# A change to a kernel

A Trainium2 kernel in raw Bass. Each change is traced through the code before it is run; then its result is given, and at the end why.

## The inputs

From the reference program:

~~~python
kernel_name = 'mk_adaln_d1_jaxref_r4_c55e5d'
_drawn_inputs = setup_inputs
def setup_inputs(seed: int=0):
    np.random.seed(seed)
    _w = jnp.asarray
    def _L0_attn_setup():
        import jax, jax.numpy as jnp
        import numpy as np
        B, T = (4, 512)
        D_MODEL = 256
        N_HEADS = 8
        HEAD_DIM = 64
        KV_LRANK = 64
        def _orthogonalize_per_head(w):
            chunks = w.reshape(N_HEADS, HEAD_DIM, D_MODEL)
            def ns(m):
                A = m @ m.T
                Bm = 1.5 * jnp.eye(HEAD_DIM, dtype=m.dtype) - 0.5 * A
                return Bm @ m
            return jax.vmap(ns)(chunks).reshape(w.shape)
        key = jax.random.key(seed)
        ks = jax.random.split(key, 6)
        def lin(k, out_dim, in_dim):
            bound = 1.0 / np.sqrt(in_dim)
            return jax.random.uniform(k, (out_dim, in_dim), jnp.float32, -bound, bound)
        Wq = _orthogonalize_per_head(lin(ks[0], N_HEADS * HEAD_DIM, D_MODEL))
        return {'x': jax.random.normal(ks[1], (B, T, D_MODEL), jnp.float32), 'Wq': Wq, 'Wkv_down': lin(ks[2], KV_LRANK, D_MODEL), 'Wk_up': lin(ks[3], N_HEADS * HEAD_DIM, KV_LRANK), 'Wv_up': lin(ks[4], N_HEADS * HEAD_DIM, KV_LRANK), 'Wo': lin(ks[5], D_MODEL, N_HEADS * HEAD_DIM)}
    _L0_attn_in = _L0_attn_setup()
    def _L0_ffn_setup():
        import jax, jax.numpy as jnp
        import numpy as np
        R = 64
        key = jax.random.key(seed)
        k1, k2, k3 = jax.random.split(key, 3)
        B, S, D_IN, D_OUT = (8, 1024, 256, 256)
        x = jax.random.normal(k1, (B, S, D_IN), dtype=jnp.float32)
        weight = jax.random.normal(k2, (D_OUT, D_IN), dtype=jnp.float32) * (1.0 / np.sqrt(D_IN))
        disha = jax.random.normal(k3, (R, D_OUT), dtype=jnp.float32) * 0.01
        return {'x': x, 'weight': weight, 'disha': disha}
    _L0_ffn_in = _L0_ffn_setup()
    _L0_c = _w((lambda *s: np.random.randn(*s).astype(np.float32) * 0.05)(16, 256))
    _L0_wmod = _w((lambda *s: np.random.randn(*s).astype(np.float32) * 0.05)(256, 6 * 256) * 256 ** (-0.5))
    _d = {'L0_attn_x': _L0_attn_in['x'], 'L0_attn_Wq': _L0_attn_in['Wq'], 'L0_attn_Wkv_down': _L0_attn_in['Wkv_down'], 'L0_attn_Wk_up': _L0_attn_in['Wk_up'], 'L0_attn_Wv_up': _L0_attn_in['Wv_up'], 'L0_attn_Wo': _L0_attn_in['Wo'], 'L0_ffn_weight': _L0_ffn_in['weight'], 'L0_ffn_disha': _L0_ffn_in['disha'], 'L0_c': _L0_c, 'L0_wmod': _L0_wmod}
    _x0 = _d['L0_attn_x']
    _d['L0_attn_x'] = jax.random.normal(jax.random.fold_in(jax.random.key(seed), 1), (16, 1024, 256), dtype=_x0.dtype)
    del _x0
    return _d
def setup_inputs(seed=0):
    import zlib
    import numpy as np
    out = dict(_drawn_inputs(seed))
    spreads = {}
    factors = {'L0_attn_Wq': 8.0,
     'L0_attn_Wkv_down': 8.0,
     'L0_attn_Wk_up': 8.0,
     'L0_attn_Wv_up': 8.0,
     'L0_attn_Wo': 8.0,
     'L0_ffn_weight': 5.997,
     'L0_ffn_disha': 37.496}
    for name, (base, spread) in spreads.items():
        noise = np.random.default_rng([zlib.crc32(name.encode()), seed]).standard_normal(out[name].shape)
        drawn = base * np.exp(spread * noise) if base else spread * noise
        out[name] = jnp.asarray(drawn.astype(out[name].dtype))
    for name, factor in factors.items():
        out[name] = (out[name] * factor).astype(out[name].dtype)
    return out
~~~

## The kernel

This version passes the check below. Parts that the changes do not touch are left out, as marked.

~~~python
from contextlib import ExitStack
import concourse.bass as bass
from concourse import mybir
P = 128
ALU = mybir.AluOpType
ACT = mybir.ActivationFunctionType
AX_X = mybir.AxisListType.X
F32 = mybir.dt.float32
F32R = mybir.dt.float32r
B, T, D = 16, 1024, 256
H, HD, R = 8, 64, 64
PAIRS = H // 2
HALF = T // 2
NT = T // P
NF = D // P
STEPS = H * NT
SCALE = float(HD) ** -0.5
EPS = 1e-5
GATE_FLOOR = 0.25
CHUNKS = 4
CT = NT // CHUNKS
RING = 4
ADDS = NT - 1
GROUPS = STEPS // NT
SPREAD_LAG, RECIP_LAG, OUT_LAG, BACK_LAG, MIX_LAG = 1, 2, 2, 3, 4
MIXED = 2
MAX_LAG = 48
STATS_STEPS = (2, 2, 3, 4, 8, 8, 9, 9)
APPLY_STEPS = (6, 10)
GATE_STEPS = ((1, 13), (3, 16), (7, 17))
def step_of(kind, i):
    return {
        "norm_t": (10, 12, 14, 15)[i % 4],
        "latent": 15 + 2 * i,
        "values_t": 20 + 2 * i,
        "query": NT * (i + 2) + 2,
        "max_row": STEPS - 4 + NT * i,
        "denominator": NT * (i + 1) + 3,
        "mixed_hi": 18 + NT * i,
        "mixed_lo": 18 + NT * i,
        "out_proj": 24 + NT * i,
        "norm2_t": 30 + NT * i,
        "h2_split": 31 + NT * i,
        "ffn": 36 + NT * i,
    }[kind]
LAST = {
    "mixed_hi": (8, 8, 9, 10),
    "mixed_lo": (8, 8, 10, 11),
    "out_proj": (8, 9, 11, 14),
    "norm2_t": (10, 13, 16, 18),
    "h2_split": (11, 14, 16, 18),
    "ffn": (12, 15, 17, 19),
}
BANK_A = {"norm_t": (2 * NF, 1), "values_t": (2, 1), "max_row": (GROUPS, 1), "denominator": (GROUPS, 0), "norm2_t": (CHUNKS, -1)}
BANK_B = {"latent": (2, 1), "query": (2 * PAIRS, 1), "out_proj": (CHUNKS, -1), "ffn": (CHUNKS, -1)}
class Count:
    def __init__(self, i, per, base):
        self.i, self.per, self.base = i, per, base
    def __add__(self, k):
        if isinstance(k, Count):
            return Count(self.i, self.per + k.per, self.base + k.base)
        return Count(self.i, self.per, self.base + k)
    def __sub__(self, k):
        return self + -k
    def __mul__(self, k):
        return Count(self.i, self.per * k, self.base * k)
    __radd__, __rmul__ = __add__, __mul__
    def value(self):
        return self.i * self.per + self.base
def value(n):
    return n.value() if isinstance(n, Count) else n
class Slot:
    def __init__(self, c, par, has_n=True, has_c=True, has_o=True):
        self.c, self.n, self.o = c, c + 1, c - 1
        self.par = par
        self.has_n, self.has_c, self.has_o = has_n, has_c, has_o
        self.lists = [self._pieces(x) for x in (BANK_A, BANK_B)]
    def _batch(self, which):
        return {1: (self.n, self.has_n), 0: (self.c, self.has_c), -1: (self.o, self.has_o)}[which]
    def step(self, kind, i):
        if kind in LAST and not self.has_c:
            return LAST[kind][i]
        return step_of(kind, i)
    def _pieces(self, bank):
        found = []
        for rank, (kind, (count, which)) in enumerate(bank.items()):
            for i in range(count):
                s = self.step(kind, i)
                w = which
                if s >= STEPS:
                    s, w = s - STEPS, which - 1
                batch, there = self._batch(w)
                if there:
                    found.append((s, rank, kind, i, w))
        return sorted(found)
    def at(self, s):
        return [(kind, i, bank, self._batch(w)[0], w) for bank, pieces in enumerate(self.lists)
                for (t, _, kind, i, w) in pieces if t == s]
    def before(self, bank):
        if isinstance(self.c, int):
            return sum(len(flagged(c).lists[bank]) for c in range(-1, self.c))
        return (self.c - 1) * len(self.lists[bank]) + flagged(1).before(bank)
    def through(self, bank, kind, i):
        names = [(k, j) for (_, _, k, j, _) in self.lists[bank]]
        return self.before(bank) + names.index((kind, i))
    def max_bank(self, m, ps_max, ps_scores):
        return ps_scores if not self.has_c and self.has_n and m % 2 else ps_max
    def max_item(self, s):
        if s >= MAX_LAG:
            return (self.n, s - MAX_LAG) if self.has_n else None
        return (self.c, STEPS - MAX_LAG + s) if self.has_c else None
def flagged(c):
    return Slot(c, c % 2, has_n=c + 1 < B, has_c=0 <= c < B, has_o=c > 0)
def first(z):
    return isinstance(z.n, int) and z.n == 0
def run_slots(eng, body):
    for c in range(-1, B + 1):
        body(flagged(c))
def need(eng, sem, count):
    if isinstance(count, Count):
        assert count.base > 0, "a wait inside the loop is against zero at first"
    if isinstance(count, Count) or count > 0:
        eng.wait_ge(sem, value(count))
def need_alone(eng, sem, count):
    need(eng, sem, count)
    eng.nop(nofuse=True)
def adaln_block(nc, x, wq, wkv_down, wk_up, wv_up, wo, weight, disha, c, wmod, out):
    gates_dram = nc.dram_tensor("gates_scratch", [B, 2 * D], F32, kind="Internal").ap()
    recip_dram = nc.dram_tensor("recip_scratch", [2, T], F32, kind="Internal").ap()
    with ExitStack() as ctx:
        def sb(name, shape, dt=F32):
            return ctx.enter_context(nc.sbuf_tensor(name, shape, dt))
        def psum(name, shape):
            return ctx.enter_context(nc.psum_tensor(name, shape, F32))
        def sem(name):
            return ctx.enter_context(nc.semaphore(name))
        ps_scores = psum("ps_score", [P, T])
        ps_max = psum("ps_max", [P, T])
        ps_mix = [psum(f"ps_mix{i}", [P, HALF]) for i in range(2)]
        ps_side = [psum("ps_side_a", [P, HALF]), psum("ps_side_b", [P, HALF])]
        ps_a, ps_b = ps_side
        ps_score = [ps_scores[:, i * HALF:(i + 1) * HALF] for i in range(2)]
        ident = sb("ident", [P, P])
        ones_cols = sb("ones_cols", [P, R])
        ones_row = sb("ones_row", [NT, P], F32R)
        minus_half = sb("minus_half", [P, NT])
        w_in_hi = sb("w_in_hi", [P, NF, H * R + P], F32R)
        w_in_lo = sb("w_in_lo", [P, NF, H * R + P], F32R)
        w_out = sb("w_out", [P, PAIRS, D])
        w_ffn = sb("w_ffn", [P, NF, D])
        mod_cols = sb("mod_cols", [P, B, 8])
        w_out_gated = sb("w_out_gated", [P, PAIRS, D])
        w_out_hi = sb("w_out_hi", [P, PAIRS, D], F32R)
        w_out_lo = sb("w_out_lo", [P, PAIRS, D], F32R)
        w_ffn_hi = sb("w_ffn_hi", [P, NF, D], F32R)
        w_ffn_lo = sb("w_ffn_lo", [P, NF, D], F32R)
        mod1 = sb("mod1", [P, 4])
# ... lines 158 to 170 left out
        query_m = sb("query_m", [P, 2, T], F32R)
        neg_max = sb("neg_max", [P, STEPS])
        max_row = [sb(f"max_row{i}", [NT, P], F32R) for i in range(2)]
        probs = sb("probs", [P, RING, T])
# ... lines 175 to 179 left out
        mixed = [sb(f"mixed{i}", [P, PAIRS, T]) for i in range(2)]
        mixed_hi = sb("mixed_hi", [P, PAIRS, CT * P], F32R)
        mixed_lo = sb("mixed_lo", [P, PAIRS, CT * P], F32R)
        x_mid = [sb(f"x_mid{i}", [P, CT, D]) for i in range(CHUNKS)]
        stats2 = [sb(f"stats2_{i}", [P, CT, 6]) for i in range(2)]
# ... lines 185 to 207 left out
        def mixed_parts(z, i):
            if not z.has_c and i % 2:
                return [query_m[:, j, :].rearrange("p (k n) -> p k n", k=PAIRS) for j in range(2)]
            return mixed_hi[:, :, :], mixed_lo[:, :, :]
        def group_queries(g):
            p, half = divmod(g, 2)
            return query[:, 2 * p:2 * p + 2, half * HALF:(half + 1) * HALF]
        def normed2(z, g):
            if not z.has_c and g % 2:
                return values[0][:, :, :].rearrange("p k n -> p (k n)").rearrange("p (j d) -> p j d", j=CT)
            return x_norm2[:, :, :]
# ... lines 219 to 256 left out
        h2_hi_done = sem("h2_hi_done")
        h2_split = sem("h2_split")
        query_hi_done = sem("query_hi_done")
        key_hi_done = sem("key_hi_done")
# ... lines 261 to 278 left out
        def _(sp):
# ... lines 280 to 294 left out
            def slot(z):
                for s in range(STEPS):
                    if s == 0 and z.has_n:
                        if not first(z):
                            need_alone(sp, a_full, z.before(0))
                            sp.dma_start(x_in[:, :, :], x_v[value(z.n)]).then_inc(x_loaded, 16)
                        else:
                            sp.wait_ge(gate_steps, 3 + CHUNKS)
                            for g in range(CHUNKS):
# ... lines 304 to 314 left out
                    if z.has_n and s == step_of("latent", 1) + 2:
                        need_alone(sp, b_drained, z.through(1, "latent", 1) + 1)
                        sp.dma_start(key_lo[1 - z.par][P - 1:P, :].bitcast(F32), ones_row[:, :].bitcast(F32)).then_inc(key_row_set, 16)
                    for j in range(GROUPS):
                        copy, row = STEPS + NT * (j - 1) + 1, step_of("max_row", j) + 1
                        late = row >= STEPS
                        b, there = (z.c, z.has_c) if late else (z.n, z.has_n)
                        if s == copy % STEPS and there:
                            need_alone(sp, scores_ready, 2 * NT * (GROUPS * b + j - 1))
                            if j == 0:
# ... lines 325 to 329 left out
                            sp.dma_start(query_m[:, j % 2, :].rearrange("p (h n) -> p h n", h=2).bitcast(F32),
                                         group_queries(j).bitcast(F32)).then_inc(query_m_copied, 16)
                        if s == row % STEPS and there:
                            need_alone(sp, a_drained, z.through(0, "max_row", j) + 1)
                            need_alone(sp, query_m_copied, 16 * (GROUPS * b + j + 1))
                            need_alone(sp, max_row_set, 16 * (GROUPS * b + j))
                            sp.dma_start(query_m[P - 1:P, j % 2, :].bitcast(F32),
                                         max_row[j % 2][:, :].bitcast(F32)).then_inc(max_row_set, 16)
                    for kind, i, bank, b, w in z.at(s - SPREAD_LAG):
                        if kind == "denominator":
                            need_alone(sp, a_drained, z.through(bank, kind, i) + 1)
                            need_alone(sp, recips_done, GROUPS * b + i)
                            for j in range(2):
                                sp.dma_start(denoms[j * R:(j + 1) * R, :], prob_total[j * R:j * R + 1, :]).then_inc(denoms_spread, 16)
                    for kind, i, bank, b, w in z.at(s - OUT_LAG):
                        if kind == "denominator":
                            need_alone(sp, recips_done, GROUPS * b + i + 1)
                            need_alone(sp, recips_back, 32 * (GROUPS * b + i - 1))
                            sp.dma_start(recip_dram[i % 2:i % 2 + 1, :], denoms_r[:, :]).then_inc(recips_out, 16)
                    for kind, i, bank, b, w in z.at(s - BACK_LAG):
                        if kind == "denominator":
                            need_alone(sp, recips_out, 16 * (GROUPS * b + i + 1))
# ... lines 352 to 354 left out
                    for g in range(CHUNKS):
                        if z.has_o and s == z.step("ffn", g) + 1:
                            need_alone(sp, b_drained, z.through(1, "ffn", g) + 1)
                            sp.dma_start(out_v[value(z.o)][:, g * CT:(g + 1) * CT, :], x_mid[g][:, :, :]).then_inc(out_stored[g], 16)
            run_slots(sp, slot)
# ... lines 360 to 362 left out
        def _(pe):
# ... lines 364 to 389 left out
            for h in range(H):
                rows = slice((h % 2) * HD, (h % 2) * HD + HD)
                bank = fold_out[2 * (h % 2) + h // 4]
                p = h // 2
                nc.tensor.matmul(bank[(h % 2) * R:(h % 2) * R + R, (p % 2) * D:(p % 2 + 1) * D],
                                 s_wv[rows, p, :], s_wo_t[rows, p, :], start=True, stop=True)
            for k in range(NF):
# ... lines 397 to 408 left out
            def project(side, rows, cols):
                products = [(w, h, f) for f in range(NF) for w, h in ((w_in_hi, h_hi), (w_in_hi, h_lo), (w_in_lo, h_hi))]
                for j, (w, h, f) in enumerate(products):
                    last = nc.tensor.matmul(side[:, :], w[:, f, rows], h[:, f, cols],
                                            start=(j == 0), stop=(j == len(products) - 1))
                return last
            def mix(z, s):
                g, k = divmod(s, NT)
                par = z.par
                if k == 0:
                    need(pe, group_mixed, GROUPS * z.c + g - 1)
                for j in range(2):
                    last = nc.tensor.matmul(ps_mix[g % 2][j * R:j * R + R, :], values[par][:, k, :],
                                     probs[:, s % RING, j * HALF:(j + 1) * HALF],
                                     start=(k == 0), stop=(k == NT - 1))
                if k == NT - 1:
                    last.then_inc(group_done, 1)
            def scores(z, s):
                g, k = divmod(s, NT)
                if z.has_c:
                    if k == 0:
                        need(pe, max_row_set, 16 * (GROUPS * z.c + g + 1))
                    if s == 0:
                        need(pe, key_row_set, 16 * (z.c + 1))
                        if isinstance(z.c, int) and z.c == 0:
                            pe.wait_ge(maxima_done, STEPS - MAX_LAG)
                    for j in range(2):
                        need(pe, exps_done, 2 * (STEPS * z.c + s) - 1 + j)
                        nc.tensor.matmul(ps_score[j], key_hi[z.par][:, k * P:(k + 1) * P],
                                         group_queries(g)[:, j, :], start=True, stop=False)
                        nc.tensor.matmul(ps_score[j], key_lo[z.par][:, k * P:(k + 1) * P],
                                         query_m[:, g % 2, j * HALF:(j + 1) * HALF],
                                         start=False, stop=True).then_inc(scores_ready, 1)
            def maximum(z, s):
                item = z.max_item(s)
                if item:
                    b, m = item
                    gm, unit = divmod(m, NT)
                    hm, qt = 2 * (gm // 2) + unit // 4, 4 * (gm % 2) + unit % 4
                    kpar = (1 - z.par) if s >= MAX_LAG else z.par
                    if m % (2 * NT) == 0:
                        made = ("query", gm + 1)
                        here = made in [p[2:4] for p in z.lists[1] if (p[4] == 0) == (s < MAX_LAG)]
                        need(pe, b_drained, z.through(1, *made) + 1 if here else z.before(1))
                    need(pe, maxima_done, STEPS * b + m - (0 if z.has_c else 1))
                    bank = z.max_bank(m, ps_max, ps_scores)
                    for half in range(2):
                        last = nc.tensor.matmul(bank[:, half * HALF:(half + 1) * HALF],
                                                query[:, hm, qt * P:(qt + 1) * P],
                                                key_hi[kpar][:, half * HALF:(half + 1) * HALF],
                                                start=True, stop=True)
                    last.then_inc(max_scores_ready, 1)
            def side_work(z, s, denominators):
                for kind, i, bank, b, w in z.at(s):
                    if (kind == "denominator") != denominators:
                        continue
                    count = z.through(bank, kind, i)
                    side = ps_side[bank]
                    if kind == "norm_t":
                        half, f = divmod(i, NF)
# ... lines 469 to 492 left out
                    elif kind == "max_row":
                        need(pe, maxima_done, STEPS * b + NT * (i + 1))
                        need(pe, a_drained, count)
                        last = nc.tensor.transpose(side[0:NT, 0:P], neg_max[:, NT * i:NT * (i + 1)], ident[:, :])
                    elif kind == "denominator":
                        need(pe, adds_done, ADDS * (GROUPS * b + i + 1))
                        need(pe, a_drained, count)
                        for j in range(2):
                            last = nc.tensor.matmul(side[j * R:(j + 1) * R, :], ones_cols[:, :],
                                                    prob_sum[i % 2][:, j * HALF:(j + 1) * HALF], start=True, stop=True)
                    elif kind == "out_proj":
                        if i == 0:
                            need(pe, w_out_split, b + 1)
# ... lines 506 to 510 left out
                        for j in range(CT):
                            for q, (mp, wp, p) in enumerate(products):
                                last = nc.tensor.matmul(side[:, j * D:(j + 1) * D], mp[:, p, j * P:(j + 1) * P],
                                                        wp[:, p, :], start=(q == 0), stop=(q == len(products) - 1))
                    elif kind == "norm2_t":
                        need(pe, x_normed2, NT * b + CT * (i + 1))
                        need(pe, a_drained, count)
                        for f in range(NF):
                            for j in range(CT):
                                last = nc.tensor.transpose(side[:, (f * CT + j) * P:(f * CT + j + 1) * P],
                                                           normed2(z, i)[:, j, f * P:(f + 1) * P], ident[:, :])
                    elif kind == "ffn":
                        need(pe, h2_split, CHUNKS * b + i + 1)
                        if i == 0:
                            need(pe, w_ffn_split, b + 1)
# ... lines 526 to 528 left out
                        for j in range(CT):
                            for q, (hp, wp, f) in enumerate(products):
                                last = nc.tensor.matmul(side[:, j * D:(j + 1) * D], hp[:, f, j * P:(j + 1) * P],
                                                        wp[:, f, :], start=(q == 0), stop=(q == len(products) - 1))
                    last.then_inc(full[bank], 1)
            def mixes(z, s):
                if s == 1 and z.has_o:
                    if not z.has_c:
                        need(pe, exps_done, 2 * STEPS * z.c)
                    zo = Slot(z.o, 1 - z.par)
                    for t in range(STEPS - MIXED, STEPS):
                        mix(zo, t)
                if s > 1 and z.has_c and s % MIXED == 1:
                    if s == MIXED + 1:
                        need(pe, a_drained, values_drained(z))
                    for t in range(s - MIXED - 1, s - 1):
                        mix(z, t)
            def slot(z):
                for s in range(STEPS):
                    scores(z, s)
                    maximum(z, s)
                    if s % MIXED == 1:
                        mixes(z, s)
                        side_work(z, s, denominators=True)
                    side_work(z, s, denominators=False)
            def values_drained(z):
                before = flagged(z.c - 1) if isinstance(z.c, int) else Slot(z.c - 1, 1 - z.par)
                if not isinstance(z.c, int):
                    names = [(kind, i) for (_, _, kind, i, _) in before.lists[0]]
                    return z.before(0) - (len(names) - names.index(("values_t", 1)) - 1)
                return before.through(0, "values_t", 1) + 1
            run_slots(pe, slot)
        @block.scalar
        def _(act):
            act.wait_ge(c_loaded, 32)
            nc.scalar.activation(s_silu[:, 0, :, :], s_c, ACT.Exp, scale=-1.0).then_inc(exp_c_made, 1)
            def split_h2(z, g):
                need(act, a_drained, z.through(0, "norm2_t", g) + 1)
                need(act, b_full, z.through(1, "ffn", g - 1) + 1 if g else z.before(1))
                nc.scalar.activation(h2_hi[:, :, :], h2_t[:, :, :], ACT.Copy).then_inc(h2_hi_done, 1)
            act.wait_ge(fold_a_kept, 8)
            nc.scalar.activation(w_in_hi[:, :, :], s_w_in, ACT.Copy).then_inc(w_hi_done, 1)
            def slot(z):
                for s in range(STEPS):
                    if z.has_c:
                        old = s - RING
                        go, ko = divmod(old, NT)
                        need(act, adds_done, ADDS * (GROUPS * z.c + go) + max(ko, 1))
                        for half in range(2):
                            need(act, scores_ready, 2 * (STEPS * z.c + s) + half + 1)
                            nc.scalar.activation(probs[:, s % RING, half * HALF:(half + 1) * HALF], ps_score[half],
                                                 ACT.Exp, scale=SCALE).then_inc(exps_done, 1)
# ... lines 581 to 584 left out
                    for g in range(CHUNKS):
                        if z.has_o and z.has_c and s == z.step("h2_split", g):
                            split_h2(z, g)
                    for g in range(CHUNKS):
                        if z.has_o and s == z.step("mixed_hi", g):
                            if g == 0:
                                need(act, group_mixed, GROUPS * (z.o + 1))
                            old = g - 1 if z.has_c else g - 2
                            need(act, b_full, z.through(1, "out_proj", old) + 1 if old >= 0 else z.before(1))
                            nc.scalar.activation(mixed_parts(z, g)[0], mixed[1 - z.par][:, :, g * CT * P:(g + 1) * CT * P],
                                                 ACT.Copy).then_inc(mixed_hi_done, 1)
                    for kind, i, bank, b, w in z.at(s):
                        count = z.through(bank, kind, i)
                        if kind == "query":
                            need(act, b_full, count + 1)
# ... lines 600 to 603 left out
                        elif kind == "latent":
                            need(act, b_full, count + 1)
                            cols = slice(i * HALF, (i + 1) * HALF)
                            nc.scalar.activation(key_hi[1 - z.par][:, cols], ps_b[:, :], ACT.Copy).then_inc(key_hi_done, 1)
                            nc.scalar.activation(latent_t[:, cols], ps_b[:, :], ACT.Copy).then_inc(key_hi_done, 1)
                        elif kind == "norm_t":
# ... lines 610 to 618 left out
                        elif kind == "values_t":
                            need(act, a_full, count + 1)
                            nc.scalar.activation(values[1 - z.par][:, 4 * i:4 * i + 4, :],
                                                 ps_a[:, :].rearrange("p (t n) -> p t n", t=4)[:, :, 0:R],
                                                 ACT.Copy).then_inc(a_drained, 1)
                        elif kind == "denominator":
                            need(act, a_full, count + 1)
                            need(act, group_mixed, GROUPS * b + i)
                            nc.scalar.activation(prob_total[:, :], ps_a[:, :], ACT.Copy).then_inc(a_drained, 1)
                        elif kind == "norm2_t":
                            if i == 0:
                                need(act, mod2_set, b + 1)
# ... lines 631 to 643 left out
        def _(pool):
# ... lines 645 to 651 left out
            def inverse_root(moments, rstd, steps, count):
                nc.gpsimd.tensor_scalar(rstd[:, 0, :], moments[:, :, 1], EPS, None, ALU.add).then_inc(steps, 1)
                nc.gpsimd.tensor_scalar(rstd[:, 2, :], moments[:, :, 0], -1.0, None, ALU.mult).then_inc(steps, 1)
                need(pool, steps, count + 2)
                n = rstd.shape[2]
                nc.gpsimd.tensor_tensor(out=rstd[:, 1, :], in0=rstd[:, 0, :], in1=minus_half[:, 0:n], op=ALU.pow).then_inc(steps, 1)
                need_alone(pool, steps, count + 3)
            def add_probs(z, s):
                g, k = divmod(s, NT)
                if k == 0:
                    return
                done = ADDS * (GROUPS * z.c + g) + k - 1
                total = prob_sum[g % 2]
                need(pool, exps_done, 2 * (STEPS * z.c + s + 1))
                if k > 1:
                    need(pool, adds_done, done)
                before = probs[:, (s - 1) % RING, :] if k == 1 else total[:, :]
                nc.gpsimd.tensor_tensor(out=total[:, :], in0=before, in1=probs[:, s % RING, :], op=ALU.add).then_inc(adds_done, 1)
            def slot(z):
                for s in range(STEPS):
                    if s == 0 and z.has_o:
                        add_probs(Slot(z.o, 1 - z.par), STEPS - 1)
                    if s > 0 and z.has_c:
                        add_probs(z, s - 1)
                    if s == 0:
                        if z.has_o:
                            need(pool, a_drained, z.before(0))
                            nc.gpsimd.tensor_copy(mod2[:, :], mod_cols[:, bass.ds(value(z.o), 1), 4:8].rearrange("p b k -> p (b k)")).then_inc(mod2_set, 1)
                    if s in APPLY_STEPS and z.has_n:
                        half = APPLY_STEPS.index(s)
                        tiles = slice(half * NT // 2, (half + 1) * NT // 2)
                        need_alone(pool, stats1_steps, 2 * NT * z.n + NT * (half + 1))
                        inverse_root(moments1[:, tiles, :], rstd1[:, :, tiles], rstd1_steps, 3 * (2 * z.n + half))
                        for t in range(NT)[tiles]:
                            nc.gpsimd.tensor_scalar(x_in[:, t, :], x_in[:, t, :], rstd1[:, 2, t:t + 1], rstd1[:, 1, t:t + 1],
                                                    ALU.add, ALU.mult).then_inc(x_normed, 1)
                    if s == APPLY_STEPS[-1] and z.has_n:
                        need(pool, a_drained, z.before(0))
                        if first(z):
                            pool.wait_ge(fold_b_kept, 10)
                        nc.gpsimd.tensor_copy(mod1[:, :], mod_cols[:, bass.ds(value(z.n), 1), 0:4].rearrange("p b k -> p (b k)")).then_inc(mod1_set, 1)
                    if s == GATE_STEPS[0][z.has_c] and z.has_o:
                        need(pool, gates_loaded, 16 * (z.o + 1))
                        need(pool, b_full, z.before(1))
                        nc.gpsimd.tensor_tensor(out=w_out_gated[:, :, :], in0=w_out[:, :, :],
                                                in1=gates[:, 0:1, :].broadcast_to([P, PAIRS, D]), op=ALU.mult).then_inc(gated, 1)
                        nc.gpsimd.tensor_tensor(out=w_ffn_gated[:, :, :], in0=w_ffn[:, :, :],
                                                in1=gates[:, 1:2, :].broadcast_to([P, NF, D]), op=ALU.mult).then_inc(gated, 1)
                    for g in range(CHUNKS):
                        if z.has_o and s == z.step("out_proj", g) + 2:
                            need_alone(pool, stats2_steps, 2 * (NT * z.o + CT * (g + 1)))
                            inverse_root(moments2[g % 2], rstd2[g % 2], rstd2_steps, 3 * (CHUNKS * z.o + g))
                            for j in range(CT):
                                nc.gpsimd.tensor_scalar(normed2(z, g)[:, j, :], x_mid[g][:, j, :], rstd2[g % 2][:, 2, j:j + 1],
                                                        rstd2[g % 2][:, 1, j:j + 1], ALU.add, ALU.mult).then_inc(x_normed2, 1)
            run_slots(pool, slot)
        @block.vector
        def _(dve):
            def statistics(n, t):
                if t == 0:
                    need(dve, x_loaded, 16 * (n + 1))
                nc.vector.bn_stats(stats1[:, t, :], x_in[:, t, :]).then_inc(stats1_steps, 1)
                need_alone(dve, stats1_steps, 2 * (NT * n + t) + 1)
                nc.vector.bn_aggr(moments1[:, t, :], stats1[:, t, :]).then_inc(stats1_steps, 1)
            dve.wait_ge(exp_c_made, 1)
            nc.vector.tensor_scalar(s_silu[:, 1, :, :], s_silu[:, 0, :, :], 1.0, None, ALU.add).then_inc(silu_steps, 1)
            dve.wait_ge(silu_steps, 1)
            nc.vector.reciprocal(s_silu[:, 0, :, :], s_silu[:, 1, :, :]).then_inc(silu_steps, 1)
            dve.wait_ge(silu_steps, 2)
            nc.vector.tensor_tensor(s_silu[:, 2, :, :], s_silu[:, 0, :, :], s_c, ALU.mult).then_inc(silu_steps, 1)
            for t in range(NT):
                statistics(0, t)
            dve.wait_ge(fold_a, 1)
            fold_out = [ps_score[0], ps_score[1], ps_mix[0], ps_mix[1]]
            for f in range(NF):
                for j in range(2):
                    nc.vector.tensor_copy(w_query[:, f, :].rearrange("p (k j n) -> p k j n", k=PAIRS, j=2)[:, :, j, :],
                                          fold_out[2 * f + j][:, 0:PAIRS * R].rearrange("p (k n) -> p k n", k=PAIRS)).then_inc(fold_a_kept, 1)
            for k in range(NF):
                nc.vector.tensor_copy(s_wo_t[:, :, k * P:(k + 1) * P],
                                      ps_max[:, k * HALF:(k + 1) * HALF].rearrange("p (q n) -> p q n", q=PAIRS)).then_inc(fold_a_kept, 1)
            for j in range(2):
                nc.vector.tensor_copy(w_latent[:, :, j * R:(j + 1) * R],
                                      ps_a[:, 0:NF * R].rearrange("p (f n) -> p f n", f=NF)).then_inc(fold_a_kept, 1)
            dve.wait_ge(fold_a, 2)
            sign, size = s_gate[0], s_gate[1]
            raw = ps_b[0:B, :].rearrange("p (j n) -> p j n", j=2)
            nc.vector.tensor_scalar(sign, raw, 0.0, 2.0, ALU.is_ge, ALU.mult).then_inc(fold_a_kept, 1)
            dve.wait_ge(fold_a_kept, 9)
            nc.vector.tensor_scalar(sign, sign, -1.0, None, ALU.add).then_inc(gate_steps, 1)
            dve.wait_ge(gate_steps, 1)
            nc.vector.tensor_tensor(size, raw, sign, ALU.mult).then_inc(gate_steps, 1)
            dve.wait_ge(gate_steps, 2)
            nc.vector.tensor_scalar(size, size, GATE_FLOOR, None, ALU.max).then_inc(gate_steps, 1)
            dve.wait_ge(gate_steps, 3)
            for g in range(CHUNKS):
                j, cols = g // 2, slice(g % 2 * P, (g % 2 + 1) * P)
                nc.vector.tensor_tensor(s_gate[g][:, j, cols], size[:, j, cols], sign[:, j, cols], ALU.mult).then_inc(gate_steps, 1)
            dve.wait_ge(fold_b, 1)
            for j in range(2):
                for k in range(2):
                    nc.vector.tensor_copy(w_out[j * R:(j + 1) * R, 2 * k:2 * k + 2, :],
                                          fold_out[2 * j + k][j * R:(j + 1) * R, :].rearrange("p (q n) -> p q n", q=2)).then_inc(fold_b_kept, 1)
            for k in range(NF):
                nc.vector.tensor_tensor(w_ffn[:, k, :], ps_max[:, k * HALF:k * HALF + D], s_disha, ALU.add).then_inc(fold_b_kept, 1)
            cols = ps_a[:, 0:8 * B].rearrange("p (j b) -> p b j", b=B)
            for j in range(2):
                nc.vector.tensor_scalar(mod_cols[:, :, 4 * j:4 * j + 4], cols[:, :, 4 * j:4 * j + 4], 0.0, None, ALU.add).then_inc(fold_b_kept, 1)
            dve.wait_ge(fold_b_kept, 8)
            for j in range(2):
                nc.vector.tensor_scalar(mod_cols[:, :, 4 * j:4 * j + 2], mod_cols[:, :, 4 * j:4 * j + 2], 1.0, None, ALU.add).then_inc(fold_b_kept, 1)
            def divide(z, s):
                for kind, i, bank, b, w in z.at(s - RECIP_LAG):
                    if kind == "denominator":
                        need(dve, denoms_spread, 32 * (GROUPS * b + i + 1))
                        need(dve, recips_out, 16 * (GROUPS * b + i))
                        nc.vector.reciprocal(denoms_r[:, :], denoms[:, :]).then_inc(recips_done, 1)
                for kind, i, bank, b, w in z.at(s - MIX_LAG):
                    if kind == "denominator":
                        need(dve, recips_back, 32 * (GROUPS * b + i + 1))
                        need(dve, group_done, GROUPS * b + i + 1)
                        mpar = z.par if w == 0 else 1 - z.par
                        p, half = divmod(i, 2)
                        nc.vector.tensor_tensor(mixed[mpar][:, p, half * HALF:(half + 1) * HALF], ps_mix[i % 2][:, :],
                                                recip[:, :], ALU.mult).then_inc(group_mixed, 1)
            dve.wait_ge(w_hi_done, 1)
            nc.vector.tensor_tensor(w_in_lo[:, :, :], s_w_in, w_in_hi[:, :, :].bitcast(F32), ALU.subtract).then_inc(w_split, 1)
            def slot(z):
                for s in range(STEPS):
                    item = z.max_item(s)
                    if item:
                        b, m = item
                        need(dve, max_scores_ready, STEPS * b + m + 1)
                        nc.vector.tensor_reduce(neg_max[:, m:m + 1], z.max_bank(m, ps_max, ps_scores)[:, :], AX_X, ALU.max, negate=True).then_inc(maxima_done, 1)
                    divide(z, s)
                    if s == GATE_STEPS[2][z.has_c] and z.has_o:
                        need(dve, w_out_hi_done, z.o + 1)
                        nc.vector.tensor_tensor(w_out_lo[:, :, :], w_out_gated[:, :, :], w_out_hi[:, :, :].bitcast(F32),
                                                ALU.subtract).then_inc(w_out_split, 1)
                        need(dve, w_ffn_hi_done, z.o + 1)
                        nc.vector.tensor_tensor(w_ffn_lo[:, :, :], w_ffn_gated, w_ffn_hi[:, :, :].bitcast(F32),
                                                ALU.subtract).then_inc(w_ffn_split, 1)
                    for g in range(CHUNKS):
                        if z.has_o and s == z.step("mixed_lo", g):
                            need(dve, mixed_hi_done, CHUNKS * z.o + g + 1)
                            hi, lo = mixed_parts(z, g)
                            nc.vector.tensor_tensor(lo, mixed[1 - z.par][:, :, g * CT * P:(g + 1) * CT * P],
                                                    hi.bitcast(F32), ALU.subtract).then_inc(mixed_split, 1)
                    for kind, i, bank, b, w in z.at(s - 1):
                        if kind == "norm_t":
                            need(dve, h_hi_done, 2 * NF * b + i + 1)
                            need(dve, a_drained, z.through(bank, kind, i) + 1)
                            half, f = divmod(i, NF)
                            cols = slice(half * HALF, (half + 1) * HALF)
                            nc.vector.tensor_tensor(h_lo[:, f, cols], h_whole[:, i % 2, :], h_hi[:, f, cols].bitcast(F32),
                                                    ALU.subtract).then_inc(h_split, 1)
                    for t in range(NT):
                        if z.has_n and not first(z) and s == STATS_STEPS[t]:
                            statistics(z.n, t)
                    for g in range(CHUNKS):
                        if z.has_o and s == z.step("h2_split", g):
                            need(dve, h2_hi_done, CHUNKS * z.o + g + 1)
                            nc.vector.tensor_tensor(h2_lo[:, :, :], h2_t[:, :, :], h2_hi[:, :, :].bitcast(F32),
                                                    ALU.subtract).then_inc(h2_split, 1)
                    for kind, i, bank, b, w in z.at(s):
                        if bank == 0:
                            continue
                        count = z.through(bank, kind, i)
                        if kind == "query":
                            need(dve, query_hi_done, 4 * PAIRS * b + 2 * (i + 1))
                            p, half = divmod(i, 2)
                            cols = slice(half * HALF, (half + 1) * HALF)
                            for j in range(2):
                                last = nc.vector.tensor_tensor(query[R:P, 2 * p + j, cols], ps_b[j * R:(j + 1) * R, :],
                                                               query[0:R, 2 * p + j, cols].bitcast(F32), ALU.subtract)
                            last.then_inc(b_drained, 1)
                        elif kind == "latent":
                            need(dve, key_hi_done, 4 * b + 2 * (i + 1))
                            cols = slice(i * HALF, (i + 1) * HALF)
                            nc.vector.tensor_tensor(key_lo[1 - z.par][:, cols], ps_b[:, :],
                                                    key_hi[1 - z.par][:, cols].bitcast(F32), ALU.subtract).then_inc(b_drained, 1)
                        elif kind == "out_proj":
                            need(dve, b_full, count + 1)
                            need(dve, x_mid_loaded[i], 16 * (b + 1))
                            nc.vector.tensor_tensor(x_mid[i][:, :, :], ps_b[:, :].rearrange("p (j d) -> p j d", j=CT),
                                                    x_mid[i][:, :, :], ALU.add).then_inc(b_drained, 1)
                            need(dve, b_drained, count + 1)
                            for j in range(CT):
                                nc.vector.bn_stats(stats2[i % 2][:, j, :], x_mid[i][:, j, :]).then_inc(stats2_steps, 1)
                            need_alone(dve, stats2_steps, 2 * (NT * b + CT * i) + CT)
                            for j in range(CT):
                                nc.vector.bn_aggr(moments2[i % 2][:, j, :], stats2[i % 2][:, j, :]).then_inc(stats2_steps, 1)
                        elif kind == "ffn":
                            need(dve, b_full, count + 1)
                            nc.vector.tensor_tensor(x_mid[i][:, :, :], ps_b[:, :].rearrange("p (j d) -> p j d", j=CT),
                                                    x_mid[i][:, :, :], ALU.add).then_inc(b_drained, 1)
            run_slots(dve, slot)
_INS = ['L0_attn_x', 'L0_attn_Wq', 'L0_attn_Wkv_down', 'L0_attn_Wk_up', 'L0_attn_Wv_up', 'L0_attn_Wo',
        'L0_ffn_weight', 'L0_ffn_disha', 'L0_c', 'L0_wmod']
_OUTS = [((B, T, D), 'float32')]
def kernel(**inputs):
    import numpy as _np
    import concourse.bacc as _bacc
    from concourse import mybir as _mybir
    from concourse.bass_utils import run_bass_kernel_spmd as _run
    nc = _bacc.Bacc("TRN2", target_bir_lowering=False, num_devices=1)
    arrays, args = {}, []
    for name in _INS:
        a = _np.ascontiguousarray(inputs[name])
        arrays[f"in_{name}_dram"] = a
        args.append(nc.dram_tensor(f"in_{name}_dram", a.shape, _mybir.dt.from_np(a.dtype), kind="ExternalInput").ap())
    for i, (shape, dtype) in enumerate(_OUTS):
        dt = _mybir.dt.from_np(_np.dtype(dtype))
        args.append(nc.dram_tensor(f"out_{i}_dram", shape, dt, kind="ExternalOutput").ap())
    adaln_block(nc, *args)
    r = _run(nc, [arrays], core_ids=[0])
    got = tuple(r.results[0][f"out_{i}_dram"] for i in range(len(_OUTS)))
    return got[0]
~~~

## The check

Each version is built for the chip and then run in the instruction-level simulator with its race detector on. The run must end, and the outputs must be finite and agree with the reference within bounds. A version can fail by a data race, a semaphore race, a deadlock, NaN or inf, wrong values, a read of memory that it has not written, or a refusal by the build. The simulator fills memory that was never written with NaN and refuses most reads of bytes that still belong to an earlier tile. The race detector takes semaphore waits and drains, with what follows from them, as order. Queue order serves between TensorE's matmuls and transposes, except in the row-tile case below; on another engine it does not order a compute instruction's write after an earlier compute instruction's read, whatever the distance. It also counts as data races, when nothing orders them, two engines on one PSUM bank and 32-partition quadrant, reads included; two matmuls from different row tiles of one tiling mode into one bank and quadrant; and two Pool instructions in which different Q7 cores both read or both write the same 16 partitions, the cores being counted from each operand's start partition. A wait on an engine's compute instruction covers its earlier compute instructions. Most reads of SBUF or PSUM bytes last written under another tensor's name are refused, padding included.

## Change 1, to the kernel above

~~~diff
--- before.py
+++ after.py
@@ -22,7 +22,7 @@
 RING = 4
 ADDS = NT - 1
 GROUPS = STEPS // NT
-SPREAD_LAG, RECIP_LAG, OUT_LAG, BACK_LAG, MIX_LAG = 1, 2, 2, 3, 4
+SPREAD_LAG, RECIP_LAG, OUT_LAG, BACK_LAG, MIX_LAG = 1, 2, 2, 3, 6
 MIXED = 2
 MAX_LAG = 48
 STATS_STEPS = (2, 2, 3, 4, 8, 8, 9, 9)
@@ -45,7 +45,7 @@
     }[kind]
 LAST = {
     "mixed_hi": (8, 8, 9, 10),
-    "mixed_lo": (8, 8, 10, 11),
+    "mixed_lo": (9, 9, 10, 11),
     "out_proj": (8, 9, 11, 14),
     "norm2_t": (10, 13, 16, 18),
     "h2_split": (11, 14, 16, 18),
@@ -766,11 +766,12 @@
                         need(dve, denoms_spread, 32 * (GROUPS * b + i + 1))
                         need(dve, recips_out, 16 * (GROUPS * b + i))
                         nc.vector.reciprocal(denoms_r[:, :], denoms[:, :]).then_inc(recips_done, 1)
-                for kind, i, bank, b, w in z.at(s - MIX_LAG):
+                zb = z if s >= MIX_LAG else flagged(z.c - 1)
+                for kind, i, bank, b, w in zb.at((s - MIX_LAG) % STEPS):
                     if kind == "denominator":
                         need(dve, recips_back, 32 * (GROUPS * b + i + 1))
                         need(dve, group_done, GROUPS * b + i + 1)
-                        mpar = z.par if w == 0 else 1 - z.par
+                        mpar = zb.par if w == 0 else 1 - zb.par
                         p, half = divmod(i, 2)
                         nc.vector.tensor_tensor(mixed[mpar][:, p, half * HALF:(half + 1) * HALF], ps_mix[i % 2][:, :],
                                                 recip[:, :], ALU.mult).then_inc(group_mixed, 1)
~~~

### Trace

1. Hunks in order.
 - `MIX_LAG` goes from 4 to 6. It moves the DVE multiply that reads `ps_mix` and `recip`, writes `mixed`, and increments `group_mixed`.
 - `LAST["mixed_lo"]` goes from (8, 8, 10, 11) to (9, 9, 10, 11). It moves the DVE split that writes `mixed_parts(z, g)[1]` and increments `mixed_split` in the last slot.
 - `divide` takes its items from `zb.at((s - MIX_LAG) % STEPS)`, where `zb` is the previous slot for s < 6, and `mpar` comes from `zb.par`.

2. Where do the multiplies land? `denominator` is at 8(i+1)+3: 11, 19, ..., 59 for i = 0..6 with w = 0. For i = 7 it is 67, which becomes step 3 of the next slot with w = -1. Adding 6 gives 17, 25, ..., 57 for i = 0..5, then 65 for i = 6, and 9 in the next slot for i = 7. Step 65 is step 1 of the next slot: s = 1 gives (1-6)%64 = 59 with `zb = flagged(z.c - 1)`, so i = 6 is found there. No group is lost or doubled, and the order stays i = 6, then 7.

3. Is `flagged(-2)` harmful at z.c = -1? It has has_c and has_o false, so `_pieces` drops every denominator, and only that kind is used. At z.c = 0, `flagged(-1)` likewise yields none. At z.c = 16, `flagged(15)` gives b = 15 and par 1, so i = 6 goes to `mixed[1]`. At s = 9 there, z.par = 0 and w = -1 also give `mixed[1]`. Parity is right.

4. Does a middle slot still flow? PE `mix` at t = 0 runs at s = 3 and waits `group_mixed` 8c-1, which i = 6 of the old batch supplies at DVE s = 1. Group 1 (t = 8) runs at s = 11 and waits 8c, supplied at DVE s = 9. Group 2 at s = 19 waits 8c+1, supplied at s = 17. ACT's denominator copy at s = 11 waits 8b, from s = 9; at s = 3 it waits 8b+7, from s = 1. `mixed_hi` at s = 18 waits 8(z.o+1), complete at s = 9. Every supplier sits earlier, and those same counts protect `ps_mix`. The DMA that refills `recip` is in lines 352 to 354, which are left out.

5. The last slot, c = 16, has_c false. `step` now uses `LAST`. ACT reaches `mixed_hi` g = 0 at s = 8 and waits `need(act, group_mixed, GROUPS * (z.o + 1))`, 128. The 128th increment is i = 7 of batch 15, at DVE s = 9. Moving `mixed_lo` to 9 puts it behind `divide(z, s)` in the same DVE step, so that pair alone is consistent.

6. What else does the DVE meet before s = 9? The `GATE_STEPS[2][0]` work is at 7 and needs ACT's gate copies; their lines are left out, but `GATE_STEPS[1][0]` is 3. At s = 8 the loop `for kind, i, bank, b, w in z.at(s)` covers bank 1. `LAST["out_proj"]` is still (8, 9, 11, 14), and `BANK_B` gives it which = -1 with has_o true, so `out_proj` 0 of batch 15 is listed at s = 8. Its code begins `need(dve, b_full, count + 1)`.

7. Who supplies that `b_full`? The PE's `out_proj` i = 0, through `last.then_inc(full[bank], 1)`. Its products read `mp`, the hi and lo parts of chunk 0. The exact wait is in lines 506 to 510, left out, but those bytes are made by ACT `mixed_hi` and DVE `mixed_lo`, and `mixed_split` is the increment that announces them; without it the PE read would be unordered even before the change.

8. The cycle in numbers: DVE at s = 8 waits for `b_full` of `out_proj` 0. PE waits for `mixed_split` 4·15+1 = 61. Increment 61 is the `mixed_lo` at DVE s = 9, behind the blocked wait. ACT is stuck as well: `group_mixed` stays at 127, because the 128th multiply is also DVE s = 9. Before the change, DVE did the multiply at s = 7 and `mixed_lo` at s = 8, ahead of the `z.at(s)` loop.

9. Is it escapable? The DVE runs its own stream in order, so a later increment cannot pass a blocked wait. Earlier slots are unaffected: with has_c true, `out_proj` is at 24 and `mixed_lo` at 18.

10. Weighing: the wraparound and parity hold, and no operand changed shape. The certain fault is in the last slot, where DVE waits at step 8 on PE work that needs DVE's own step 9. The forecast is a hang, after fifteen batches have been stored.

Verdict before the run: it deadlocks (chance of passing: 4 in 100).

### Result

The version deadlocked.

~~~text
DeadlockException: Deadlock detected!
simulate(): machine quiescent with 5 timeline(s) still parked — deadlock:
  Core 0: DVE waits for PE, PE waits for DVE.
  Core 0: DVE is stuck at I-37221 (EventSemaphore, just before kernel.py:837): b_full (Sem131) is 280 and must be >= 281. PE I-20997 (Matmult, kernel.py:513) would add 1, but comes 24 instructions after I-20973, where PE is stuck; 7 more instructions would add to it.
  Core 0: PE is stuck at I-20973 (EventSemaphore, just before kernel.py:513): mixed_split (Sem141) is 60 and must be >= 61. DVE I-37234 (TensorTensor, kernel.py:799) would add 1, but comes 9 instructions after I-37221, where DVE is stuck; 3 more instructions would add to it.
  Core 0: ACT is stuck at I-28417 (EventSemaphore, just before kernel.py:594): group_mixed (Sem154) is 127 and must be >= 128. DVE I-37232 (TensorTensor, kernel.py:776) would add 1, but comes 8 instructions after I-37221, where DVE is stuck.
  Core 0: SP is stuck at I-3909 (EventSemaphore, just before kernel.py:358): b_drained (Sem133) is 280 and must be >= 284. DVE I-37222 (TensorTensor, kernel.py:837) would add 1, but comes 1 instruction after I-37221, where DVE is stuck; 7 more instructions would add to it.
  Core 0: PL is stuck at I-32133 (EventSemaphore, just before kernel.py:653): stats2_steps (Sem161) is 240 and must be >= 244. DVE I-37224 (BNStats, kernel.py:841) would add 1, but comes 2 instructions after I-37221, where DVE is stuck; 15 more instructions would add to it.
~~~

## Trying a fix

Steps 6 to 8 found it: DVE at `kernel.py:837` is `out_proj` 0 at step 8, `b_full` 280 against 281; the `mixed_split` 61 that PE needs and the `group_mixed` 128 that ACT needs come at step 9. `out_proj` 0 must not precede `mixed_lo` 0.

~~~diff
--- before.py
+++ after.py
@@ -47,5 +47,5 @@
     "mixed_hi": (8, 8, 9, 10),
     "mixed_lo": (9, 9, 10, 11),
-    "out_proj": (8, 9, 11, 14),
+    "out_proj": (9, 9, 11, 14),
     "norm2_t": (10, 13, 16, 18),
     "h2_split": (11, 14, 16, 18),
~~~

At step 9 DVE now runs the last multiply, both `mixed_lo` splits, then `out_proj` 0 and 1, so increments 128 and 61 precede the wait for 281. Bank order and counts stay the same. Pool handles chunks 0 and 1 both at step 11, in order, and PE's `norm2_t` 0 can wait for that. ACT's chunk 2 needs only `out_proj` 0. The left-out load and wait lines are the remaining risk, a small one. Chance of passing: 94 in 100.

The patched version passed the check.

The run confirms that one entry of `LAST` ends the deadlock; it tests neither larger lags nor a chip, on which the patched version was not run. The patch cures the fault: `out_proj` 0 now shares DVE step 9 with `out_proj` 1, behind both `mixed_lo` splits. `MIX_LAG` stays at 6. Pool's chunk 0 work moves from step 10 to 11 in the last slot. `mixed_hi` at 8 can stay: no printed DVE wait before `divide` at step 9 needs it.

## Why change 1 failed

The rule, from code and message: a wait must not precede, on its own engine, the increment it depends on. Before the change, `mixed_lo` 0 and `out_proj` 0 shared a DVE step, and the `mixed_lo` loop stands ahead of the `z.at(s)` loop. A chip would hang too: the Trainium skill's hang page names unsatisfiable semaphore waits, and its PSUM page calls the VectorE queue strict FIFO.

The trace in hindsight. Steps 7 and 8 decided it, and they hold. The recount of the multiplies in steps 2 and 5 holds as well, with the last two at steps 1 and 9 of the next slot.

Step 7 rested on left-out lines: it inferred PE's `mixed_split` wait from the producers of chunk 0, and the message confirms it. Step 6 left the gate work at DVE step 7 open; DVE got past it to the `out_proj` wait, so that doubt closes. The refill of `recip`, left open in step 4, closes too: the patched version keeps `MIX_LAG` at 6 and passes.

To carry over. When a lag in such a step schedule grows, recheck the drain slot's separate `LAST` table row by row. On each engine, every step that waits on another engine must come after the same engine's work that the other engine needs in order to end that wait; within one step, the order of the loops decides.
